# A change to a kernel

A Trainium2 kernel in raw Bass. Each change is traced through the code before it is run; then its result is given, and at the end why.

## The inputs

From the reference program:

~~~python
kernel_name = 'mk_adaln_d1_jaxref_r8_3e5533'
~~~

The reference program's inputs, by name, type and shape:

~~~text
L0_attn_x: float32 [2, 1024, 128]
L0_attn_Wq: float32 [256, 128]
L0_attn_Wk: float32 [256, 128]
L0_attn_Wv: float32 [1024, 128]
L0_attn_Wk_enc: float32 [256, 128]
L0_attn_Wv_enc: float32 [1024, 128]
L0_attn_Wout: float32 [128, 1024]
L0_ffn_W1: float32 [8, 128, 512]
L0_ffn_b1: float32 [8, 512]
L0_ffn_W2: float32 [8, 512, 128]
L0_ffn_b2: float32 [8, 128]
L0_ffn_Wr: float32 [128, 8]
L0_ffn_br: float32 [8]
L0_c: float32 [2, 128]
L0_wmod: float32 [128, 768]
~~~

## The kernel

This version passes the check below. Parts that the changes do not touch are left out, as marked.

~~~python
from contextlib import ExitStack
import concourse.bass as bass
from concourse import mybir
F32 = mybir.dt.float32
F16 = mybir.dt.float16
BF16 = mybir.dt.bfloat16
ACT = mybir.ActivationFunctionType
ALU = mybir.AluOpType
AX = mybir.AxisListType
P = 128
B, N, D = 2, 1024, 128
H, FD, HD = 16, 16, 64
ENC = 64
E, PF = 8, 512
PT = PF // P
TILES = B * N // P
BT = N // P
PAIRS = H // 2
NP = B * PAIRS
CH = 4
CT = TILES // CH
VW = 130
VROW = (2 * BT + 1) * VW
EPS = 1e-12
LN_EPS = 1e-5
SQ_SCALE = 0.25 * 2.0 ** -0.5
SQ_BIAS = 2.0 ** -0.5
A_BUFS = 4
S_BUFS = 2
LAG = 3
def _units():
    first = lambda s: [(0, 512, s, 0, 0), (512, 384, s, 1, 128), (896, 128, s, 3, 384)]
    full = lambda s, j: [(0, 512, s, j, 512), (512, 512, s, j + 1, 512)]
    last = lambda s: [(0, 512, s, 4, 512), (512, 384, s, 5, 640), (896, 128, s, 7, 896)]
    mid = [(0, 256, 0, 2, 256), (256, 256, 0, 6, 768), (512, 256, 1, 2, 256), (768, 256, 1, 6, 768)]
    enc = [(0, 512, None, "enc", 0), (512, 512, None, "enc", 512)]
    return [enc, first(0), first(1), mid, full(0, 0), full(0, 2), last(0), full(1, 0), full(1, 2), last(1)]
UNITS = _units()
NU = len(UNITS)
MASKED = (1, 2, 3, 6, 9)
DONE_AFTER = {3: [(0, 0), (1, 0)], 6: [(0, 1)], 9: [(1, 1)]}
GROUPS = [(0, 0), (1, 0), (0, 1), (1, 1)]
def adaln_block(nc, x, wqkT, wvT, woT, w1, b1T, w2, b2, wr, br, cT, wmod, ident, half_count, before, out):
    ctx = ExitStack()
    with ctx:
        def sb(name, shape, dt):
            return ctx.enter_context(nc.sbuf_tensor(name, shape, dt))
        def sem(name):
            return ctx.enter_context(nc.semaphore(name))
        xs = sb("xs", [P, TILES, D], F32)
        hTf = sb("hTf", [P, TILES * P], F32)
        hh = sb("hh", [P, TILES * P], F16)
        hl = sb("hl", [P, TILES * P], F16)
        ch = sb("ch", [P, TILES * P], F16)
        cl = sb("cl", [P, TILES * P], F16)
        WA = 3 * 256 + 3 * 1024
        wah = sb("wah", [P, WA], F16)
        wal = sb("wal", [P, WA], F16)
        Q0, K0, KE0, V0, VE0, O0 = 0, 256, 512, 768, 768 + 1024, 768 + 2048
# ... lines 60 to 63 left out
        C = sb("C", [P, NP, BT, 2, HD + 1], F32)
# ... lines 65 to 67 left out
        def view(byte, shape, dt):
            n = 1
            for s in shape:
                n *= s
            size = n * (4 if dt == F32 else 2)
            a = arena[:, byte // 4:(byte + size) // 4]
            if dt != F32:
                a = a.bitcast(dt)
            if len(shape) > 1:
                names = "abcd"[:len(shape)]
                a = a.rearrange(f"p ({' '.join(names)}) -> p {' '.join(names)}",
                                **{n_: s for n_, s in zip(names, shape)})
            return a
# ... lines 81 to 85 left out
        plain = {n_: view(8192 * i, [B, 2, N], F16) for i, n_ in enumerate(("qh", "ql", "kh", "kl"))}
        A32 = [view(4096 * i, [1024], F32) for i in range(A_BUFS)]
        Alo = [view(16384 + 2048 * i, [1024], F16) for i in range(A_BUFS)]
        SLOT = 9088
        qS = [view(24576 + SLOT * i, [N], F16) for i in range(2)]
        kS = [view(24576 + SLOT * i + 2048, [N + P], F16) for i in range(2)]
        vS = [view(24576 + SLOT * i + 4352, [VROW], F16) for i in range(2)]
# ... lines 93 to 97 left out
        G = [view(8192 * i, [PT, 512], F32) for i in range(2)]
        Glo = [view(16384 + 4096 * i, [PT, 512], F16) for i in range(2)]
        acc = view(32768, [TILES, D], F32)
        kenc_sb = hTf[:, 0:N].bitcast(F16).rearrange("p (b c s g t) -> p b c s g t", b=B, c=2, s=2, g=2)
        kenc = [[[kenc_sb[:, b, part, s] for s in range(2)] for part in range(2)] for b in range(B)]
        vencst = sb("vencst", [P, B, PAIRS, VW], F16)
        stats = view(30720 + 1024, [TILES, 6], F32)
# ... lines 105 to 114 left out
        zr = sb("zr", [P, 2, H], F32)
        wrs = sb("wrs", [P, E], F32)
        brs = sb("brs", [P, E], F32)
        bef = view(45568, [E, E], F32)
        b1s = sb("b1s", [P, E, PT], F32)
        b2s = view(45056, [D], F32)
# ... lines 121 to 126 left out
        ps = ctx.enter_context(nc.psum_tensor("ps", [P, 8, 512], F32))
        Sb = [ps[:, 2 * i:2 * i + 2, :].rearrange("p a b -> p (a b)") for i in range(2)]
        sQ = nc.dram_tensor("scratch_q", [B, P, PAIRS, N], F16, kind="Internal").ap()
        sK = nc.dram_tensor("scratch_k", [B, P, PAIRS, N], F16, kind="Internal").ap()
        sKE = nc.dram_tensor("scratch_k_enc", [B, P, PAIRS, P], F16, kind="Internal").ap()
        sV = nc.dram_tensor("scratch_v", [NP, P, VROW], F16, kind="Internal").ap()
        ld_c = sem("c_loaded"); ld_x = sem("x_loaded"); ld_wa = sem("attn_weights_loaded")
# ... lines 134 to 138 left out
        setup_done = sem("setup_done"); kenc_zero = sem("kenc_zeroed"); pool_turn = sem("pool_turn")
        st_done = sem("bn_stats_done"); agg_done = sem("bn_aggr_done")
# ... lines 141 to 147 left out
        enc_ps = sem("enc_products"); enc_hi = sem("enc_hi"); enc_lo = sem("enc_lo")
        slot = [sem("slot0_loaded"), sem("slot1_loaded")]
# ... lines 150 to 152 left out
        y_free = sem("y_bank_free")
        z_done = sem("z_done"); an_done = sem("normalized"); at_ps = sem("attn_transposed")
        at_hi = sem("attnT_hi"); at_lo = sem("attnT_lo"); o_ps = sem("out_products"); g_done = sem("gated")
        x1_done = sem("x1_done")
# ... lines 157 to 161 left out
        prj_c = sem("running_sums_out"); count_done = sem("half_counts_in_C"); chain = sem("vector_chain"); z0 = sem("den_ready"); dn_free = sem("down_bank_free")
        TOTAL_PRJ = 5 * 4
        def part_at(name, c, g):
            return plain[name][:, bass.ds(c // 2, 1), g, bass.ds((c % 2) * 512, 512)].rearrange("p a t -> p (a t)")
        def sums_at(c, i, half):
            at = C[:, bass.ds((c // 2) * PAIRS + 4 * half, 4), bass.ds((c % 2) * CT + i, 1), :, 0:HD]
            return at.rearrange("p n a s e -> p (n a) s e")
        block = ctx.enter_context(nc.Block())
        @block.sync
        def _(sp):
            sp.dma_start(cs[:], cT).then_inc(ld_c, 16)
            sp.dma_start(wms, wmod).then_inc(ld_c, 16)
            for q in range(4):
                sp.dma_start(xs[:, CT * q:CT * q + CT, :],
                             x[CT * q:CT * q + CT].rearrange("t p d -> p t d")).then_inc(ld_x, 16)
            sp.dma_start(id32[:], ident).then_inc(ld_k, 16)
            sp.dma_start(wst[:, 0:V0], wqkT).then_inc(ld_wa, 16)
            sp.dma_start(wst[:, V0:O0], wvT).then_inc(ld_wa, 16)
            sp.dma_start(wst[:, O0:WA], woT).then_inc(ld_wa, 16)
            sp.dma_start(ffs, w1).then_inc(ld_w1, 16)
            for dst, src in ((hc[:], half_count), (wrs[:], wr), (b1s[:], b1T)):
# ... lines 183 to 186 left out
            def store_v(c):
                for i in range(CT):
                    sp.wait_ge(prj_out, 12 * c + 4 + 2 * (i + 1))
                    b, t = c // 2, CT * (c % 2) + i
                    sp.dma_start(sV[PAIRS * b:PAIRS * (b + 1), :, 2 * VW * t:2 * VW * (t + 1)].rearrange("n p v -> p n v"),
                                 vst[:, i % 2]).then_inc(v_stored[i % 2], 16)
            def store_stack(b):
                for name, dst, rows in (("qh", sQ, (0, 2)), ("ql", sQ, (1, 3)), ("kh", sK, (0, 1)), ("kl", sK, (2, 3))):
                    for s in range(2):
                        for r in rows:
                            to = dst[b, 64 * s + 16 * r:64 * s + 16 * r + 16].rearrange("i (k g) t -> k i (g t)", g=2)
                            sp.dma_start(to, plain[name][64 * s:64 * s + 64, b].rearrange("p g t -> p (g t)"))\
                              .then_inc(stacked[b], 16)
            def store_encoder(b):
                sp.wait_ge(enc_lo, 2 * b + 1)
                for part, rows in ((0, (0, 1)), (1, (2, 3))):
                    for s in range(2):
                        for r in rows:
                            to = sKE[b, 64 * s + 16 * r:64 * s + 16 * r + 16].rearrange("i (k g) t -> k i (g t)", g=2)
                            sp.dma_start(to, kenc[b][part][s][64 * s:64 * s + 64].rearrange("p g t -> p (g t)"))\
                              .then_inc(stacked[b], 16)
                sp.wait_ge(enc_lo, 2 * b + 2)
                sp.dma_start(sV[PAIRS * b:PAIRS * (b + 1), :, 2 * VW * BT:VROW].rearrange("n p v -> p n v"), vencst[:, b]).then_inc(stacked[b], 16)
            sp.sem_inc(v_stored[0], 16)
            sp.sem_inc(v_stored[1], 16)
            for c in range(CH):
                store_v(c)
                if c % 2:
                    store_stack(c // 2)
            store_encoder(0)
            store_encoder(1)
            def load(n, hf):
                for dst, src in ((qS[hf], sQ), (kS[hf][:, 0:N], sK), (kS[hf][:, N:N + P], sKE)):
                    at = src[bass.ds(n // PAIRS, 1), :, bass.ds(n % PAIRS, 1), :]
                    sp.dma_start(dst, at.rearrange("a p n t -> (a p) (n t)")).then_inc(slot[hf], 16)
                sp.dma_start(vS[hf], sV[bass.ds(n, 1)].rearrange("a p t -> (a p) t")).then_inc(slot[hf], 16)
            STACK = 16 * (16 + 8 + 1)
            for hf in range(2):
                sp.wait_ge(v_stored[hf], 16 * (TILES // 2 + 1))
            for b in range(B):
                sp.wait_ge(stacked[b], STACK)
            sp.wait_ge(ff_split, 4)
            load(0, 0)
            load(1, 1)
            sp.dma_start(bef, before).then_inc(ld_b2, 16)
            for q in range(4):
                sp.dma_start(b2s[32 * q:32 * q + E, :], b2).then_inc(ld_b2, 16)
# ... lines 234 to 242 left out
        def _(gp):
# ... lines 244 to 249 left out
            for n, (ready, hi, lo) in enumerate(((ld_w1, w1h[:].rearrange("p e f -> p (e f)"), w1l[:].rearrange("p e f -> p (e f)")),
                                                 (ld_w2, w2h[:].rearrange("p e a d -> p (e a d)"), w2l[:].rearrange("p e a d -> p (e a d)")))):
                gp.wait_ge(ready, 16)
                gp.tensor_scalar(hi, ffs, 1.0, 0.0, ALU.mult, ALU.add).then_inc(ff_split, 1)
                gp.wait_ge(ff_split, 2 * n + 1)
                gp.tensor_tensor(lo, ffs, hi, ALU.subtract).then_inc(ff_split, 1)
            gp.wait_ge(clo_done, B)
            gp.memset(hTf[:, 0:N], 0.0).then_inc(kenc_zero, 1)
            def tri(ap, blocks):
                return nc.gpsimd.affine_select(out=ap, in_=ap, compare_op=ALU.is_ge, fill=0.0, base=0,
                                               pattern=[[0, blocks], [1, P]], channel_multiplier=-1)
            def squared(it, k):
                gp.wait_ge(sq_done, it * (2 * NU) + (k + 1))
                gp.sem_inc(pool_turn, 1)
            with gp.Fori(0, NP // 2) as it:
# ... lines 265 to 277 left out
            gp.sem_inc(an_done, 2)
            with gp.Fori(0, BT) as t:
                for b in range(B):
                    gp.wait_ge(z_done, t * 2 + (b + 1))
                    src = C[:, PAIRS * b:PAIRS * (b + 1), bass.ds(t, 1), :, 0:HD].rearrange("p n a s e -> p (n a) s e")
                    zz = zr[:, b, :].rearrange("p (n s) -> p n s", s=2)[:, :, :, None].to_broadcast([P, PAIRS, 2, HD])
                    gp.wait_ge(at_ps, t * 2 + (b + 1))
                    gp.sem_inc(pool_turn, 1)
                    gp.tensor_tensor(an[b].rearrange("p (n s) e -> p n s e", s=2), src, zz, ALU.mult).then_inc(an_done, 1)
        @block.scalar
        def _(act):
            act.wait_ge(ld_c, 32)
            nc.scalar.activation(scT[:], cs[:], ACT.Silu).then_inc(silu_done, 1)
            def stddev(k):
                act.wait_ge(var_done, k)
                nc.scalar.activation(rs[:, 1, :], rs[:, 0, :], ACT.Sqrt).then_inc(std_done, 1)
            def hidden_hi(k):
                with act.Fori(0, CH) as c:
                    act.wait_ge(hTf_done, CH * k + c + 1)
                    nc.scalar.activation(hh[:, bass.ds(c * 512, 512)], hTf[:, bass.ds(c * 512, 512)], ACT.Copy).then_inc(hh_done, 1)
# ... lines 298 to 301 left out
            for b in range(B):
                act.wait_ge(scan_done, b + 1)
                nc.scalar.activation(ch[:, N * b:N * b + N], cums, ACT.Copy, scale=0.5).then_inc(chi_done, 1)
            act.wait_ge(setup_done, 1)
            act.wait_ge(clo_done, B)
            act.wait_ge(count_done, 1)
            act.sem_inc(prj_c, 8)
            with act.Fori(0, CH) as c:
                for u in range(TOTAL_PRJ):
# ... lines 311 to 321 left out
                    else:
                        i, half = (u - 12) // 2, u % 2
                        nc.scalar.activation(sums_at(c, i, half), bank.rearrange("p (a s e) -> p a s e", a=4, s=2),
                                             ACT.Copy).then_inc(prj_c, 1)
            act.wait_ge(kenc_zero, 1)
            for b in range(B):
                act.wait_ge(enc_ps, 2 * b + 1)
                for s in range(2):
                    nc.scalar.activation(kenc_sb[:, b, 0, s, :, 64 * s:64 * s + 64],
                                         ps[:, 4, 0:128].rearrange("p (g t) -> p g t", g=2), ACT.Copy).then_inc(enc_hi, 1)
                act.wait_ge(enc_ps, 2 * b + 2)
                for s in range(2):
                    nc.scalar.activation(vencst[64 * s:64 * s + 64, b, :, 0:HD],
                                         ps[64 * s:64 * s + 64, 5, :].rearrange("p (a e) -> p a e", e=HD), ACT.Copy).then_inc(enc_hi, 1)
            nc.scalar.preload_act_table(ACT.Square)
            with act.Fori(0, NP // 2) as it:
                for k in range(2 * NU):
                    act.wait_ge(s_ready, it * (2 * NU) + (k + 1))
                    act.wait_ge(av_done, it * (2 * NU) + (k + 1))
                    nc.scalar.activation(A32[k % A_BUFS], Sb[k % S_BUFS], ACT.Square, bias=sqb[:, 0:1],
# ... lines 342 to 362 left out
        def _(v):
            step = [0]
            def link(ins):
                step[0] += 1
                ins.then_inc(chain, 1)
                v.wait_ge(chain, step[0])
            v.wait_ge(silu_done, 1)
            nc.vector.tensor_copy(scb, scT[:, :, None].to_broadcast([P, B, P])).then_inc(scb_done, 1)
            def statistics(k):
                if k == 0:
                    v.wait_ge(ld_x, 16 * CH)
                for t in range(TILES):
                    nc.vector.bn_stats(stats[:, t, :], xs[:, t, :]).then_inc(st_done, 1)
                for t in range(TILES):
                    v.wait_ge(st_done, TILES * k + t + 1)
                    nc.vector.bn_aggr(mv[:, t, :], stats[:, t, :]).then_inc(agg_done, 1)
                v.wait_ge(agg_done, TILES * (k + 1))
                nc.vector.tensor_scalar(rs[:, 0, :], mv[:, :, 1], LN_EPS, None, ALU.add).then_inc(var_done, 1)
                v.wait_ge(var_done, k + 1)
                v.wait_ge(std_done, k + 1)
                link(nc.vector.reciprocal(rs[:, 2, :], rs[:, 1, :]))
                link(nc.vector.tensor_tensor(rs[:, 3, :], rs[:, 2, :], rs[:, 2, :], ALU.mult))
                link(nc.vector.tensor_tensor(rs[:, 3, :], rs[:, 3, :], rs[:, 0, :], ALU.mult))
                link(nc.vector.tensor_scalar(rs[:, 3, :], rs[:, 3, :], -0.5, 1.5, ALU.mult, ALU.add))
                link(nc.vector.tensor_tensor(rs[:, 2, :], rs[:, 2, :], rs[:, 3, :], ALU.mult))
            def normalise(k, dst):
                for t in range(TILES):
                    last = nc.vector.tensor_scalar(dst[:, t, :], xs[:, t, :], mv[:, t, 0:1], rs[:, 2, t:t + 1],
                                                   ALU.subtract, ALU.mult)
                    if t % CT == CT - 1:
                        last.then_inc(xn_done, 1)
            def modulate(k):
                for c in range(CH):
                    v.wait_ge(tr_done, CH * k + c + 1)
                    b = c // 2
                    nc.vector.tensor_scalar(hTf[:, 512 * c:512 * c + 512], ps[:, 4 + c % 2, :],
                                            modT[:, 2 * k + 1, b:b + 1], modT[:, 2 * k, b:b + 1],
                                            ALU.mult, ALU.add).then_inc(hTf_done, 1)
            def hidden_lo(k):
                with v.Fori(0, CH) as c:
                    v.wait_ge(hh_done, CH * k + c + 1)
                    nc.vector.tensor_tensor(hl[:, bass.ds(c * 512, 512)], hTf[:, bass.ds(c * 512, 512)],
                                            hh[:, bass.ds(c * 512, 512)], ALU.subtract).then_inc(hl_done, 1)
# ... lines 406 to 423 left out
            for b in range(B):
# ... lines 425 to 427 left out
                nc.vector.tensor_tensor_scan(cums, hTf[:, N * b:N * b + N], hTf[:, N * b:N * b + N], 0.0,
                                             ALU.add, ALU.bypass).then_inc(scan_done, 1)
                v.wait_ge(chi_done, b + 1)
                nc.vector.scalar_tensor_tensor(out=cl[:, N * b:N * b + N], in0=cums, scalar=0.5,
                                               in1=ch[:, N * b:N * b + N], op0=ALU.mult, op1=ALU.subtract).then_inc(clo_done, 1)
            v.wait_ge(ld_k, 16 * 5)
            for n in range(NP):
                last = nc.vector.tensor_copy(C[:, n, :, :, HD], hc[:, :, None].to_broadcast([P, BT, 2]))
            last.then_inc(count_done, 1)
            v.wait_ge(setup_done, 1)
            with v.Fori(0, CH) as c:
                for u in range(12):
# ... lines 440 to 445 left out
                    elif u < 12:
# ... lines 447 to 449 left out
                        nc.vector.tensor_tensor(pair[:, :, :, HD + 1:2 * HD + 1], bank.rearrange("p (a s e) -> p a s e", a=4, s=2),
                                                pair[:, :, :, 0:HD], ALU.subtract).then_inc(prj_out, 1)
            for b in range(B):
                v.wait_ge(enc_hi, 4 * b + 2)
                for s in range(2):
                    last = nc.vector.tensor_tensor(kenc_sb[:, b, 1, s, :, 64 * s:64 * s + 64],
                                                   ps[:, 4, 0:128].rearrange("p (g t) -> p g t", g=2),
                                                   kenc_sb[:, b, 0, s, :, 64 * s:64 * s + 64], ALU.subtract)
                last.then_inc(enc_lo, 1)
                v.wait_ge(enc_hi, 4 * b + 4)
                for s in range(2):
                    last = nc.vector.tensor_tensor(vencst[64 * s:64 * s + 64, b, :, HD + 1:2 * HD + 1],
                                                   ps[64 * s:64 * s + 64, 5, :].rearrange("p (a e) -> p a e", e=HD),
                                                   vencst[64 * s:64 * s + 64, b, :, 0:HD], ALU.subtract)
                last.then_inc(enc_lo, 1)
            def low(it, k):
                if k % NU in MASKED or k % NU == 0:
                    n = sum(1 for j in range(k + 1) if j % NU in MASKED or j % NU == 0)
                    v.wait_ge(mk_done, it * (2 * (len(MASKED) + 1)) + n)
                else:
                    v.wait_ge(sq_done, it * (2 * NU) + (k + 1))
                a = A32[k % A_BUFS]
                hi = a.bitcast(BF16).rearrange("p (n two) -> p n two", two=2)[:, :, 1]
                nc.vector.tensor_tensor(Alo[k % A_BUFS], a, hi, ALU.subtract).then_inc(lo_done, 1)
            def evacuate(it, k):
                hf = k // NU
                v.wait_ge(av_done, it * (2 * NU) + (k + 1 + A_BUFS))
                for s, half in DONE_AFTER[k % NU]:
                    acc_c = C[:, bass.ds(it * 2 + hf, 1), 4 * half:4 * half + 4, s, :].rearrange("p a t e -> p (a t) e")
                    y = ps[:, 4 + 2 * s + half, 0:4 * (HD + 1)].rearrange("p (t e) -> p t e", t=4)
                    nc.vector.tensor_tensor(acc_c, y, acc_c, ALU.add).then_inc(y_free, 1)
# ... lines 481 to 489 left out
            with v.Fori(0, BT) as t:
                for b in range(B):
                    den = C[:, PAIRS * b:PAIRS * (b + 1), bass.ds(t, 1), :, HD].rearrange("p n a s -> p (n a) s")
                    if b == 0:
                        v.wait_ge(y_free, 4 * NP + 4)
                    v.wait_ge(an_done, t * 2 + (b + 1))
                    nc.vector.tensor_scalar(zr[:, b, :].rearrange("p (n s) -> p n s", s=2), den, EPS, None, ALU.add).then_inc(z0, 1)
                    v.wait_ge(z0, t * 2 + (b + 1))
                    nc.vector.reciprocal(zr[:, b, :], zr[:, b, :]).then_inc(z_done, 1)
                for b in range(B):
                    v.wait_ge(at_hi, t * 2 + (b + 1))
                    nc.vector.tensor_tensor(aTl[b].rearrange("p a t -> p (a t)"), Sb[b], aTh[b].rearrange("p a t -> p (a t)"),
                                            ALU.subtract).then_inc(at_lo, 1)
                for b in range(B):
                    xt = xs[:, bass.ds(t + BT * b, 1), :].rearrange("p a d -> p (a d)")
                    v.wait_ge(o_ps, t * 2 + (b + 1) + 2)
                    nc.vector.tensor_tensor(tmp[b], ps[:, 4 + b, 0:D], gate[:, b, :], ALU.mult).then_inc(g_done, 1)
                    v.wait_ge(g_done, t * 2 + (b + 1) + 2)
                    nc.vector.tensor_tensor(xt, xt, tmp[b], ALU.add).then_inc(x1_done, 1)
            v.wait_ge(x1_done, TILES)
            statistics(1)
# ... lines 511 to 547 left out
                def accumulate(e):
                    v.wait_ge(dn_ps, c * E + (e + 1) + 2)
                    v.wait_ge(dn_free, c * E + (e + 2))
                    for i in range(CT):
                        at = acc[:, bass.ds(c * CT + i, 1), :].rearrange("p a d -> p (a d)")
                        last = nc.vector.scalar_tensor_tensor(
                            out=at, in0=ps[:, 4 + e % 2, i * D:(i + 1) * D],
                            scalar=wts[:, bass.ds(c * CT + i, 1), e:e + 1].rearrange("p a b -> p (a b)"),
                            in1=at, op0=ALU.mult, op1=ALU.add)
                    last.then_inc(dn_free, 1)
# ... lines 558 to 573 left out
        def _(pe):
            mm = nc.tensor.matmul
            def three(dst, sh, sl, mh, ml):
                mm(dst, sh, mh, start=True, stop=False)
                mm(dst, sh, ml, start=False, stop=False)
                return mm(dst, sl, mh, start=False, stop=True)
            def transposes(k, src):
                for c in range(CH):
                    pe.wait_ge(xn_done, CH * k + c + 1)
                    if c >= 2:
                        pe.wait_ge(hTf_done, CH * k + c - 1)
                    for i in range(CT):
                        last = nc.tensor.transpose(ps[:, 4 + c % 2, i * P:(i + 1) * P], src[:, CT * c + i, :], id32[:])
                    last.then_inc(tr_done, 1)
# ... lines 588 to 599 left out
            pe.wait_ge(wa_lo, 1)
            pe.wait_ge(hl_done, CH)
            pe.wait_ge(clo_done, B)
            with pe.Fori(0, CH) as c:
                for u in range(TOTAL_PRJ):
                    if u < 4:
                        pe.wait_ge(prj_c, c * 8 + (u + 5))
                    elif u < 16:
                        pe.wait_ge(prj_out, c * 12 + (u - 3))
# ... lines 609 to 621 left out
            for b in range(B):
                if b:
                    pe.wait_ge(enc_lo, 2 * b - 1)
                t = slice(N * b, N * b + ENC)
                for g in range(2):
                    w = slice(KE0 + P * g, KE0 + P * (g + 1))
                    last = three(ps[:, 4, ENC * g:ENC * (g + 1)], wah[:, w], wal[:, w], hh[:, t], hl[:, t])
                last.then_inc(enc_ps, 1)
                if b:
                    pe.wait_ge(enc_lo, 2 * b)
                for s in range(2):
                    w = slice(VE0 + 512 * s, VE0 + 512 * (s + 1))
                    last = three(ps[64 * s:64 * s + 64, 5, :], hh[:, t], hl[:, t], wah[:, w], wal[:, w])
                last.then_inc(enc_ps, 1)
            def scores(it, k):
                hf, unit = (k // NU) % 2, UNITS[k % NU]
                if k % NU == 0:
                    pe.wait_ge(slot[hf], it * 64 + 64 * (1 + k // (2 * NU)))
                if k >= S_BUFS:
                    pe.wait_ge(sq_done, it * (2 * NU) + (k + 1 - S_BUFS))
                for off, w, s, j, q0 in unit:
                    rows = slice(0, P) if j == "enc" else slice(64 * s, 64 * s + 64)
                    cols = slice(N, N + P) if j == "enc" else slice(P * j, P * (j + 1))
                    last = mm(Sb[k % S_BUFS][:, off:off + w], kS[hf][rows, cols], qS[hf][rows, q0:q0 + w], start=True, stop=True)
                last.then_inc(s_ready, 1)
            def products(hf, k, blocks, first):
                a = A32[k % A_BUFS]
                hi = a.bitcast(BF16).rearrange("p (n two) -> p n two", two=2)[:, :, 1]
                for n, (off, s, j, i) in enumerate(blocks):
                    y = ps[:, 4 + 2 * s + i // 4, (i % 4) * (HD + 1):(i % 4 + 1) * (HD + 1)]
                    rows = slice(64 * s, 64 * s + 64) if j == "enc" else slice(0, P)
                    t = 2 * VW * BT if j == "enc" else VW * (2 * j + s)
                    vv = vS[hf][rows, t:t + VW]
                    one = dict(start=False, stop=True, skip_group_check=True)
                    mm(y, hi[rows, off:off + P], vv[:, 0:HD + 1], start=first and n == 0, stop=True, skip_group_check=True)
                    mm(y[:, 0:HD], hi[rows, off:off + P], vv[:, HD + 1:2 * HD + 1], **one)
                    last = mm(y, Alo[k % A_BUFS][rows, off:off + P], vv[:, 0:HD + 1], **one)
                return last
            def weighted(it, k):
                hf, kk = k // NU, k % NU
                pe.wait_ge(lo_done, it * (2 * NU) + (k + 1))
                if kk == 0:
                    for n, (s, half) in enumerate(GROUPS[:3]):
                        pe.wait_ge(y_free, it * 8 + (4 * hf + n + 1))
                        products(hf, k, [(512 * half + P * m, s, "enc", 4 * half + m) for m in range(4)], True)
                    return
                blocks = [(off + P * m, s, j, q0 // P + m) for off, w, s, j, q0 in UNITS[kk] for m in range(w // P)]
                last = products(hf, k, blocks, False)
                if kk == 1:
                    s, half = GROUPS[3]
                    pe.wait_ge(y_free, it * 8 + (4 * hf + 4))
                    last = products(hf, k - 1, [(512 * half + P * m, s, "enc", 4 * half + m) for m in range(4)], True)
                last.then_inc(av_done, 2 if kk == 1 else 1)
            pe.sem_inc(av_done, A_BUFS)
            for k in range(LAG):
# ... lines 677 to 687 left out
            with pe.Fori(0, BT) as t:
                for b in range(B):
                    pe.wait_ge(an_done, t * 2 + (b + 1) + 2)
# ... lines 691 to 723 left out
                def up(e):
                    for pt in range(PT):
                        pe.wait_ge(g_ok, c * (E * PT) + (e * PT + pt + 1))
                        w = slice(P * pt, P * (pt + 1))
                        three(ps[:, pt, :], w1h[:, e, w], w1l[:, e, w], hh[:, bass.ds(c * 512, 512)],
                              hl[:, bass.ds(c * 512, 512)]).then_inc(up_ps, 1)
                def down(e):
                    pe.wait_ge(dn_free, c * E + (e + 1))
                    pe.wait_ge(glo, c * (2 * E) + (2 * e + 2))
                    hi = G[e % 2].bitcast(BF16).rearrange("p a (n two) -> p a n two", two=2)[:, :, :, 1]
                    for i in range(CT):
                        bank, t = ps[:, 4 + e % 2, i * D:(i + 1) * D], slice(P * i, P * (i + 1))
                        for pt in range(PT):
                            mm(bank, hi[:, pt, t], w2h[:, e, pt, :], start=pt == 0, stop=False)
                            mm(bank, hi[:, pt, t], w2l[:, e, pt, :], start=False, stop=False)
                            last = mm(bank, Glo[e % 2][:, pt, t], w2h[:, e, pt, :], start=False, stop=pt == PT - 1)
                    last.then_inc(dn_ps, 1)
# ... lines 741 to 745 left out
def kernel(L0_attn_x, L0_attn_Wq, L0_attn_Wk, L0_attn_Wv, L0_attn_Wk_enc, L0_attn_Wv_enc, L0_attn_Wout,
# ... lines 747 to 751 left out
    def groups(w):
        return a(w).reshape(4, 2, 2, FD, D).transpose(4, 1, 2, 0, 3).reshape(D, 256)
# ... lines 754 to 775 left out
    for name, value in arrays.items():
        feed[name + "_dram"] = np.ascontiguousarray(value)
        args[name] = nc.dram_tensor(name + "_dram", value.shape, F32, kind="ExternalInput").ap()
    out = nc.dram_tensor("out_dram", (TILES, P, D), F32, kind="ExternalOutput").ap()
# ... lines 780 to 783 left out
~~~

## The check

Each version is built for the chip and then run in the instruction-level simulator with its race detector on. The run must end, and the outputs must be finite and agree with the reference within bounds. A version can fail by a data race, a semaphore race, a deadlock, NaN or inf, wrong values, a read of memory that it has not written, or a refusal by the build. The simulator fills memory that was never written with NaN and refuses most reads of bytes that still belong to an earlier tile.

## Change 1, to the kernel above

~~~diff
--- before.py
+++ after.py
@@ -20,7 +20,7 @@
 CH = 4
 CT = TILES // CH
 VW = 130
-VROW = (2 * BT + 1) * VW
+VROW = 2 * (BT + 1) * VW
 EPS = 1e-12
 LN_EPS = 1e-5
 SQ_SCALE = 0.25 * 2.0 ** -0.5
@@ -86,10 +86,11 @@
         plain = {n_: view(8192 * i, [B, 2, N], F16) for i, n_ in enumerate(("qh", "ql", "kh", "kl"))}
         A32 = [view(4096 * i, [1024], F32) for i in range(A_BUFS)]
         Alo = [view(16384 + 2048 * i, [1024], F16) for i in range(A_BUFS)]
-        SLOT = 9088
-        qS = [view(24576 + SLOT * i, [N], F16) for i in range(2)]
-        kS = [view(24576 + SLOT * i + 2048, [N + P], F16) for i in range(2)]
-        vS = [view(24576 + SLOT * i + 4352, [VROW], F16) for i in range(2)]
+        SLOT = 2 * (N + 2 * N + P + VROW)
+        SLOT0 = 49152 - 1024 - 2 * SLOT
+        qS = [view(SLOT0 + SLOT * i, [N], F16) for i in range(2)]
+        kS = [view(SLOT0 + SLOT * i + 2 * N, [2 * N + P], F16) for i in range(2)]
+        vS = [view(SLOT0 + SLOT * i + 2 * (3 * N + P), [VROW], F16) for i in range(2)]
         an = [view(4096 * i, [H, HD], F32) for i in range(2)]
         aTh = [view(8192 + 2048 * i, [PAIRS, P], F16) for i in range(2)]
         aTl = [view(12288 + 2048 * i, [PAIRS, P], F16) for i in range(2)]
@@ -101,7 +102,7 @@
         kenc_sb = hTf[:, 0:N].bitcast(F16).rearrange("p (b c s g t) -> p b c s g t", b=B, c=2, s=2, g=2)
         kenc = [[[kenc_sb[:, b, part, s] for s in range(2)] for part in range(2)] for b in range(B)]
         vencst = sb("vencst", [P, B, PAIRS, VW], F16)
-        stats = view(30720 + 1024, [TILES, 6], F32)
+        stats = view(31744, [TILES, 6], F32)
         mv = sb("mv", [P, TILES, 2], F32)
         rs = sb("rs", [P, 4, TILES], F32)
         cs = sb("cs", [P, B], F32)
@@ -112,12 +113,12 @@
         gtmp = view(8192 + WA * 4 + 6 * D * 4, [4, P], F32)
         hc = sb("hc", [P, BT], F32)
         sqb = sb("sqb", [P, 1], F32)
-        zr = sb("zr", [P, 2, H], F32)
+        zr = view(18432, [NP, BT, 2], F32)
         wrs = sb("wrs", [P, E], F32)
         brs = sb("brs", [P, E], F32)
-        bef = view(45568, [E, E], F32)
+        bef = view(48640, [E, E], F32)
         b1s = sb("b1s", [P, E, PT], F32)
-        b2s = view(45056, [D], F32)
+        b2s = view(48128, [D], F32)
         sco = view(0, [TILES, E], F32)
         rk = view(512, [TILES, E], F32)
         cmp2 = arena[:, 4096:4096 + 2048].rearrange("p (a b c) -> p a b c", a=2 * TILES, b=E)
@@ -130,13 +131,13 @@
         sK = nc.dram_tensor("scratch_k", [B, P, PAIRS, N], F16, kind="Internal").ap()
         sKE = nc.dram_tensor("scratch_k_enc", [B, P, PAIRS, P], F16, kind="Internal").ap()
         sV = nc.dram_tensor("scratch_v", [NP, P, VROW], F16, kind="Internal").ap()
-        ld_c = sem("c_loaded"); ld_x = sem("x_loaded"); ld_wa = sem("attn_weights_loaded")
+        ld_c = sem("c_loaded"); ld_x = [sem(f"x_loaded{q}") for q in range(CH)]; ld_wa = sem("attn_weights_loaded")
         ld_w1 = sem("w1_loaded"); ld_w2 = sem("w2_loaded"); ld_k = sem("consts_loaded"); ld_b2 = sem("b2_loaded")
         silu_done = sem("silu_done"); scb_done = sem("silu_broadcast")
         mod_ps = sem("mod_products"); mod_done = sem("mod_evacuated")
         gate_step = sem("gate_step"); gate_done = sem("gate_done")
         wa_hi = sem("wa_hi"); wa_lo = sem("wa_lo"); ff_split = sem("ffn_split")
-        setup_done = sem("setup_done"); kenc_zero = sem("kenc_zeroed"); pool_turn = sem("pool_turn")
+        setup_done = sem("setup_done"); kenc_zero = sem("kenc_zeroed"); pool_turn = sem("pool_turn"); enc_stored = sem("encoder_stored"); slot_zeroed = sem("slots_zeroed")
         st_done = sem("bn_stats_done"); agg_done = sem("bn_aggr_done")
         var_done = sem("var_plus_eps"); std_done = sem("std_done"); rstd_step = sem("rstd_step")
         xn_done = sem("xn_done"); tr_done = sem("transposed"); hTf_done = sem("hTf_done")
@@ -173,7 +174,7 @@
             sp.dma_start(wms, wmod).then_inc(ld_c, 16)
             for q in range(4):
                 sp.dma_start(xs[:, CT * q:CT * q + CT, :],
-                             x[CT * q:CT * q + CT].rearrange("t p d -> p t d")).then_inc(ld_x, 16)
+                             x[CT * q:CT * q + CT].rearrange("t p d -> p t d")).then_inc(ld_x[q], 16)
             sp.dma_start(id32[:], ident).then_inc(ld_k, 16)
             sp.dma_start(wst[:, 0:V0], wqkT).then_inc(ld_wa, 16)
             sp.dma_start(wst[:, V0:O0], wvT).then_inc(ld_wa, 16)
@@ -190,13 +191,6 @@
                     b, t = c // 2, CT * (c % 2) + i
                     sp.dma_start(sV[PAIRS * b:PAIRS * (b + 1), :, 2 * VW * t:2 * VW * (t + 1)].rearrange("n p v -> p n v"),
                                  vst[:, i % 2]).then_inc(v_stored[i % 2], 16)
-            def store_stack(b):
-                for name, dst, rows in (("qh", sQ, (0, 2)), ("ql", sQ, (1, 3)), ("kh", sK, (0, 1)), ("kl", sK, (2, 3))):
-                    for s in range(2):
-                        for r in rows:
-                            to = dst[b, 64 * s + 16 * r:64 * s + 16 * r + 16].rearrange("i (k g) t -> k i (g t)", g=2)
-                            sp.dma_start(to, plain[name][64 * s:64 * s + 64, b].rearrange("p g t -> p (g t)"))\
-                              .then_inc(stacked[b], 16)
             def store_encoder(b):
                 sp.wait_ge(enc_lo, 2 * b + 1)
                 for part, rows in ((0, (0, 1)), (1, (2, 3))):
@@ -204,27 +198,33 @@
                         for r in rows:
                             to = sKE[b, 64 * s + 16 * r:64 * s + 16 * r + 16].rearrange("i (k g) t -> k i (g t)", g=2)
                             sp.dma_start(to, kenc[b][part][s][64 * s:64 * s + 64].rearrange("p g t -> p (g t)"))\
-                              .then_inc(stacked[b], 16)
+                              .then_inc(enc_stored, 16)
                 sp.wait_ge(enc_lo, 2 * b + 2)
-                sp.dma_start(sV[PAIRS * b:PAIRS * (b + 1), :, 2 * VW * BT:VROW].rearrange("n p v -> p n v"), vencst[:, b]).then_inc(stacked[b], 16)
+                for s in range(2):
+                    rows, col = slice(64 * s, 64 * s + 64), VW * (2 * BT + s)
+                    sp.dma_start(sV[PAIRS * b:PAIRS * (b + 1), rows, col:col + VW].rearrange("n p v -> p n v"),
+                                 vencst[rows, b]).then_inc(enc_stored, 16)
             sp.sem_inc(v_stored[0], 16)
             sp.sem_inc(v_stored[1], 16)
+            store_encoder(0)
+            store_encoder(1)
             for c in range(CH):
                 store_v(c)
-                if c % 2:
-                    store_stack(c // 2)
-            store_encoder(0)
-            store_encoder(1)
             def load(n, hf):
-                for dst, src in ((qS[hf], sQ), (kS[hf][:, 0:N], sK), (kS[hf][:, N:N + P], sKE)):
-                    at = src[bass.ds(n // PAIRS, 1), :, bass.ds(n % PAIRS, 1), :]
+                lo, hi, V2 = slice(0, 64), slice(64, P), 2 * VW * BT
+                for dst, src, rows in ((qS[hf], sQ, slice(0, P)), (kS[hf][lo, 0:N], sK, lo), (kS[hf][hi, N:2 * N], sK, hi),
+                                       (kS[hf][:, 2 * N:], sKE, slice(0, P))):
+                    at = src[bass.ds(n // PAIRS, 1), rows, bass.ds(n % PAIRS, 1), :]
                     sp.dma_start(dst, at.rearrange("a p n t -> (a p) (n t)")).then_inc(slot[hf], 16)
-                sp.dma_start(vS[hf], sV[bass.ds(n, 1)].rearrange("a p t -> (a p) t")).then_inc(slot[hf], 16)
-            STACK = 16 * (16 + 8 + 1)
+                for rows, c0, c1 in ((slice(0, P), 0, V2), (lo, V2, V2 + VW), (hi, V2 + VW, V2 + 2 * VW)):
+                    sp.dma_start(vS[hf][rows, c0:c1], sV[bass.ds(n, 1), rows, c0:c1].rearrange("a p t -> (a p) t"))\
+                      .then_inc(slot[hf], 16)
+            sp.wait_ge(enc_stored, 16 * B * (8 + 2))
+            sp.wait_ge(slot_zeroed, 1)
             for hf in range(2):
                 sp.wait_ge(v_stored[hf], 16 * (TILES // 2 + 1))
             for b in range(B):
-                sp.wait_ge(stacked[b], STACK)
+                sp.wait_ge(stacked[b], 16 * 16)
             sp.wait_ge(ff_split, 4)
             load(0, 0)
             load(1, 1)
@@ -255,6 +255,24 @@
                 gp.tensor_tensor(lo, ffs, hi, ALU.subtract).then_inc(ff_split, 1)
             gp.wait_ge(clo_done, B)
             gp.memset(hTf[:, 0:N], 0.0).then_inc(kenc_zero, 1)
+            def store_stack(b):
+                for name, dst, rows in (("qh", sQ, (0, 2)), ("ql", sQ, (1, 3)), ("kh", sK, (0, 1)), ("kl", sK, (2, 3))):
+                    for s in range(2):
+                        for r in rows:
+                            to = dst[b, 64 * s + 16 * r:64 * s + 16 * r + 16].rearrange("i (k g) t -> k i (g t)", g=2)
+                            gp.dma_start(to, plain[name][64 * s:64 * s + 64, b].rearrange("p g t -> p (g t)"))\
+                              .then_inc(stacked[b], 16)
+            for b in range(B):
+                gp.wait_ge(prj_out, 12 * (2 * b + 1) + 4)
+                store_stack(b)
+            for b in range(B):
+                gp.wait_ge(stacked[b], 16 * 16)
+            for hf in range(2):
+                gp.memset(kS[hf][64:P, 0:N], 0.0)
+                gp.memset(kS[hf][0:64, N:2 * N], 0.0)
+                gp.memset(vS[hf][64:P, 2 * VW * BT:2 * VW * BT + VW], 0.0)
+                last = gp.memset(vS[hf][0:64, 2 * VW * BT + VW:VROW], 0.0)
+            last.then_inc(slot_zeroed, 1)
             def tri(ap, blocks):
                 return nc.gpsimd.affine_select(out=ap, in_=ap, compare_op=ALU.is_ge, fill=0.0, base=0,
                                                pattern=[[0, blocks], [1, P]], channel_multiplier=-1)
@@ -275,12 +293,12 @@
                         squared(it, k)
                         tri(a.rearrange("p (b c) -> p b c", b=2)[:, :, 0:P], 2)
                         tri(a[:, 896:1024].rearrange("p (b c) -> p b c", b=1), 1).then_inc(mk_done, 1)
-            gp.sem_inc(an_done, 2)
+            gp.wait_ge(z_done, 1)
             with gp.Fori(0, BT) as t:
                 for b in range(B):
-                    gp.wait_ge(z_done, t * 2 + (b + 1))
                     src = C[:, PAIRS * b:PAIRS * (b + 1), bass.ds(t, 1), :, 0:HD].rearrange("p n a s e -> p (n a) s e")
-                    zz = zr[:, b, :].rearrange("p (n s) -> p n s", s=2)[:, :, :, None].to_broadcast([P, PAIRS, 2, HD])
+                    zz = zr[:, PAIRS * b:PAIRS * (b + 1), bass.ds(t, 1), :].rearrange("p n a s -> p (n a) s")[:, :, :, None]\
+                        .to_broadcast([P, PAIRS, 2, HD])
                     gp.wait_ge(at_ps, t * 2 + (b + 1))
                     gp.sem_inc(pool_turn, 1)
                     gp.tensor_tensor(an[b].rearrange("p (n s) e -> p n s e", s=2), src, zz, ALU.mult).then_inc(an_done, 1)
@@ -302,6 +320,16 @@
             for b in range(B):
                 act.wait_ge(scan_done, b + 1)
                 nc.scalar.activation(ch[:, N * b:N * b + N], cums, ACT.Copy, scale=0.5).then_inc(chi_done, 1)
+            act.wait_ge(kenc_zero, 1)
+            for b in range(B):
+                act.wait_ge(enc_ps, 2 * b + 1)
+                for s in range(2):
+                    nc.scalar.activation(kenc_sb[:, b, 0, s, :, 64 * s:64 * s + 64],
+                                         ps[:, 4, 0:128].rearrange("p (g t) -> p g t", g=2), ACT.Copy).then_inc(enc_hi, 1)
+                act.wait_ge(enc_ps, 2 * b + 2)
+                for s in range(2):
+                    nc.scalar.activation(vencst[64 * s:64 * s + 64, b, :, 0:HD],
+                                         ps[64 * s:64 * s + 64, 5, :].rearrange("p (a e) -> p a e", e=HD), ACT.Copy).then_inc(enc_hi, 1)
             act.wait_ge(setup_done, 1)
             act.wait_ge(clo_done, B)
             act.wait_ge(count_done, 1)
@@ -323,16 +351,6 @@
                         i, half = (u - 12) // 2, u % 2
                         nc.scalar.activation(sums_at(c, i, half), bank.rearrange("p (a s e) -> p a s e", a=4, s=2),
                                              ACT.Copy).then_inc(prj_c, 1)
-            act.wait_ge(kenc_zero, 1)
-            for b in range(B):
-                act.wait_ge(enc_ps, 2 * b + 1)
-                for s in range(2):
-                    nc.scalar.activation(kenc_sb[:, b, 0, s, :, 64 * s:64 * s + 64],
-                                         ps[:, 4, 0:128].rearrange("p (g t) -> p g t", g=2), ACT.Copy).then_inc(enc_hi, 1)
-                act.wait_ge(enc_ps, 2 * b + 2)
-                for s in range(2):
-                    nc.scalar.activation(vencst[64 * s:64 * s + 64, b, :, 0:HD],
-                                         ps[64 * s:64 * s + 64, 5, :].rearrange("p (a e) -> p a e", e=HD), ACT.Copy).then_inc(enc_hi, 1)
             nc.scalar.preload_act_table(ACT.Square)
             with act.Fori(0, NP // 2) as it:
                 for k in range(2 * NU):
@@ -370,9 +388,10 @@
             nc.vector.tensor_copy(scb, scT[:, :, None].to_broadcast([P, B, P])).then_inc(scb_done, 1)
             def statistics(k):
                 if k == 0:
-                    v.wait_ge(ld_x, 16 * CH)
-                for t in range(TILES):
-                    nc.vector.bn_stats(stats[:, t, :], xs[:, t, :]).then_inc(st_done, 1)
+                    for t in range(TILES):
+                        if t % CT == 0:
+                            v.wait_ge(ld_x[t // CT], 16)
+                        nc.vector.bn_stats(stats[:, t, :], xs[:, t, :]).then_inc(st_done, 1)
                 for t in range(TILES):
                     v.wait_ge(st_done, TILES * k + t + 1)
                     nc.vector.bn_aggr(mv[:, t, :], stats[:, t, :]).then_inc(agg_done, 1)
@@ -430,6 +449,19 @@
                 v.wait_ge(chi_done, b + 1)
                 nc.vector.scalar_tensor_tensor(out=cl[:, N * b:N * b + N], in0=cums, scalar=0.5,
                                                in1=ch[:, N * b:N * b + N], op0=ALU.mult, op1=ALU.subtract).then_inc(clo_done, 1)
+            for b in range(B):
+                v.wait_ge(enc_hi, 4 * b + 2)
+                for s in range(2):
+                    last = nc.vector.tensor_tensor(kenc_sb[:, b, 1, s, :, 64 * s:64 * s + 64],
+                                                   ps[:, 4, 0:128].rearrange("p (g t) -> p g t", g=2),
+                                                   kenc_sb[:, b, 0, s, :, 64 * s:64 * s + 64], ALU.subtract)
+                last.then_inc(enc_lo, 1)
+                v.wait_ge(enc_hi, 4 * b + 4)
+                for s in range(2):
+                    last = nc.vector.tensor_tensor(vencst[64 * s:64 * s + 64, b, :, HD + 1:2 * HD + 1],
+                                                   ps[64 * s:64 * s + 64, 5, :].rearrange("p (a e) -> p a e", e=HD),
+                                                   vencst[64 * s:64 * s + 64, b, :, 0:HD], ALU.subtract)
+                last.then_inc(enc_lo, 1)
             v.wait_ge(ld_k, 16 * 5)
             for n in range(NP):
                 last = nc.vector.tensor_copy(C[:, n, :, :, HD], hc[:, :, None].to_broadcast([P, BT, 2]))
@@ -449,19 +481,6 @@
                         pair = vst[:, i % 2, 4 * half:4 * half + 4].rearrange("p a (s v) -> p a s v", s=2)
                         nc.vector.tensor_tensor(pair[:, :, :, HD + 1:2 * HD + 1], bank.rearrange("p (a s e) -> p a s e", a=4, s=2),
                                                 pair[:, :, :, 0:HD], ALU.subtract).then_inc(prj_out, 1)
-            for b in range(B):
-                v.wait_ge(enc_hi, 4 * b + 2)
-                for s in range(2):
-                    last = nc.vector.tensor_tensor(kenc_sb[:, b, 1, s, :, 64 * s:64 * s + 64],
-                                                   ps[:, 4, 0:128].rearrange("p (g t) -> p g t", g=2),
-                                                   kenc_sb[:, b, 0, s, :, 64 * s:64 * s + 64], ALU.subtract)
-                last.then_inc(enc_lo, 1)
-                v.wait_ge(enc_hi, 4 * b + 4)
-                for s in range(2):
-                    last = nc.vector.tensor_tensor(vencst[64 * s:64 * s + 64, b, :, HD + 1:2 * HD + 1],
-                                                   ps[64 * s:64 * s + 64, 5, :].rearrange("p (a e) -> p a e", e=HD),
-                                                   vencst[64 * s:64 * s + 64, b, :, 0:HD], ALU.subtract)
-                last.then_inc(enc_lo, 1)
             def low(it, k):
                 if k % NU in MASKED or k % NU == 0:
                     n = sum(1 for j in range(k + 1) if j % NU in MASKED or j % NU == 0)
@@ -487,15 +506,11 @@
                 evacuate(it, 2 * NU - 1)
             v.sem_inc(at_lo, 2)
             v.sem_inc(g_done, 2)
+            v.wait_ge(y_free, 4 * NP + 4)
+            nc.vector.tensor_scalar(zr[:], C[:, :, :, :, HD], EPS, None, ALU.add).then_inc(z0, 1)
+            v.wait_ge(z0, 1)
+            nc.vector.reciprocal(zr[:], zr[:]).then_inc(z_done, 1)
             with v.Fori(0, BT) as t:
-                for b in range(B):
-                    den = C[:, PAIRS * b:PAIRS * (b + 1), bass.ds(t, 1), :, HD].rearrange("p n a s -> p (n a) s")
-                    if b == 0:
-                        v.wait_ge(y_free, 4 * NP + 4)
-                    v.wait_ge(an_done, t * 2 + (b + 1))
-                    nc.vector.tensor_scalar(zr[:, b, :].rearrange("p (n s) -> p n s", s=2), den, EPS, None, ALU.add).then_inc(z0, 1)
-                    v.wait_ge(z0, t * 2 + (b + 1))
-                    nc.vector.reciprocal(zr[:, b, :], zr[:, b, :]).then_inc(z_done, 1)
                 for b in range(B):
                     v.wait_ge(at_hi, t * 2 + (b + 1))
                     nc.vector.tensor_tensor(aTl[b].rearrange("p a t -> p (a t)"), Sb[b], aTh[b].rearrange("p a t -> p (a t)"),
@@ -506,7 +521,8 @@
                     nc.vector.tensor_tensor(tmp[b], ps[:, 4 + b, 0:D], gate[:, b, :], ALU.mult).then_inc(g_done, 1)
                     v.wait_ge(g_done, t * 2 + (b + 1) + 2)
                     nc.vector.tensor_tensor(xt, xt, tmp[b], ALU.add).then_inc(x1_done, 1)
-            v.wait_ge(x1_done, TILES)
+                    v.wait_ge(x1_done, t * 2 + (b + 1))
+                    nc.vector.bn_stats(stats[:, bass.ds(t + BT * b, 1), :].rearrange("p a d -> p (a d)"), xt).then_inc(st_done, 1)
             statistics(1)
             normalise(1, xn2)
             modulate(1)
@@ -600,6 +616,20 @@
             pe.wait_ge(wa_lo, 1)
             pe.wait_ge(hl_done, CH)
             pe.wait_ge(clo_done, B)
+            for b in range(B):
+                if b:
+                    pe.wait_ge(enc_lo, 2 * b - 1)
+                t = slice(N * b, N * b + ENC)
+                for g in range(2):
+                    w = slice(KE0 + P * g, KE0 + P * (g + 1))
+                    last = three(ps[:, 4, ENC * g:ENC * (g + 1)], wah[:, w], wal[:, w], hh[:, t], hl[:, t])
+                last.then_inc(enc_ps, 1)
+                if b:
+                    pe.wait_ge(enc_lo, 2 * b)
+                for s in range(2):
+                    w = slice(VE0 + 512 * s, VE0 + 512 * (s + 1))
+                    last = three(ps[64 * s:64 * s + 64, 5, :], hh[:, t], hl[:, t], wah[:, w], wal[:, w])
+                last.then_inc(enc_ps, 1)
             with pe.Fori(0, CH) as c:
                 for u in range(TOTAL_PRJ):
                     if u < 4:
@@ -619,43 +649,27 @@
                         last = three(bank, xh[:, bass.ds(c * 512 + P * i, P)], xl[:, bass.ds(c * 512 + P * i, P)],
                                      wah[:, w:w + 512], wal[:, w:w + 512])
                     last.then_inc(prj_ps, 1)
-            for b in range(B):
-                if b:
-                    pe.wait_ge(enc_lo, 2 * b - 1)
-                t = slice(N * b, N * b + ENC)
-                for g in range(2):
-                    w = slice(KE0 + P * g, KE0 + P * (g + 1))
-                    last = three(ps[:, 4, ENC * g:ENC * (g + 1)], wah[:, w], wal[:, w], hh[:, t], hl[:, t])
-                last.then_inc(enc_ps, 1)
-                if b:
-                    pe.wait_ge(enc_lo, 2 * b)
-                for s in range(2):
-                    w = slice(VE0 + 512 * s, VE0 + 512 * (s + 1))
-                    last = three(ps[64 * s:64 * s + 64, 5, :], hh[:, t], hl[:, t], wah[:, w], wal[:, w])
-                last.then_inc(enc_ps, 1)
             def scores(it, k):
                 hf, unit = (k // NU) % 2, UNITS[k % NU]
                 if k % NU == 0:
-                    pe.wait_ge(slot[hf], it * 64 + 64 * (1 + k // (2 * NU)))
+                    pe.wait_ge(slot[hf], it * 112 + 112 * (1 + k // (2 * NU)))
                 if k >= S_BUFS:
                     pe.wait_ge(sq_done, it * (2 * NU) + (k + 1 - S_BUFS))
                 for off, w, s, j, q0 in unit:
-                    rows = slice(0, P) if j == "enc" else slice(64 * s, 64 * s + 64)
-                    cols = slice(N, N + P) if j == "enc" else slice(P * j, P * (j + 1))
-                    last = mm(Sb[k % S_BUFS][:, off:off + w], kS[hf][rows, cols], qS[hf][rows, q0:q0 + w], start=True, stop=True)
+                    col = 2 * N if j == "enc" else N * s + P * j
+                    last = mm(Sb[k % S_BUFS][:, off:off + w], kS[hf][:, col:col + P], qS[hf][:, q0:q0 + w], start=True, stop=True)
                 last.then_inc(s_ready, 1)
             def products(hf, k, blocks, first):
                 a = A32[k % A_BUFS]
                 hi = a.bitcast(BF16).rearrange("p (n two) -> p n two", two=2)[:, :, 1]
                 for n, (off, s, j, i) in enumerate(blocks):
                     y = ps[:, 4 + 2 * s + i // 4, (i % 4) * (HD + 1):(i % 4 + 1) * (HD + 1)]
-                    rows = slice(64 * s, 64 * s + 64) if j == "enc" else slice(0, P)
-                    t = 2 * VW * BT if j == "enc" else VW * (2 * j + s)
-                    vv = vS[hf][rows, t:t + VW]
+                    t = VW * (2 * (BT if j == "enc" else j) + s)
+                    vv = vS[hf][:, t:t + VW]
                     one = dict(start=False, stop=True, skip_group_check=True)
-                    mm(y, hi[rows, off:off + P], vv[:, 0:HD + 1], start=first and n == 0, stop=True, skip_group_check=True)
-                    mm(y[:, 0:HD], hi[rows, off:off + P], vv[:, HD + 1:2 * HD + 1], **one)
-                    last = mm(y, Alo[k % A_BUFS][rows, off:off + P], vv[:, 0:HD + 1], **one)
+                    mm(y, hi[:, off:off + P], vv[:, 0:HD + 1], start=first and n == 0, stop=True, skip_group_check=True)
+                    mm(y[:, 0:HD], hi[:, off:off + P], vv[:, HD + 1:2 * HD + 1], **one)
+                    last = mm(y, Alo[k % A_BUFS][:, off:off + P], vv[:, 0:HD + 1], **one)
                 return last
             def weighted(it, k):
                 hf, kk = k // NU, k % NU
@@ -672,6 +686,7 @@
                     pe.wait_ge(y_free, it * 8 + (4 * hf + 4))
                     last = products(hf, k - 1, [(512 * half + P * m, s, "enc", 4 * half + m) for m in range(4)], True)
                 last.then_inc(av_done, 2 if kk == 1 else 1)
+            pe.wait_ge(prj_c, 8 * CH + 8)
             pe.sem_inc(av_done, A_BUFS)
             for k in range(LAG):
                 scores(0, k)
@@ -687,7 +702,7 @@
             pe.sem_inc(o_ps, 2)
             with pe.Fori(0, BT) as t:
                 for b in range(B):
-                    pe.wait_ge(an_done, t * 2 + (b + 1) + 2)
+                    pe.wait_ge(an_done, t * 2 + (b + 1))
                     pe.wait_ge(at_lo, t * 2 + (b + 1))
                     for p in range(PAIRS):
                         last = nc.tensor.transpose(Sb[b][:, P * p:P * (p + 1)],
~~~

### Trace

1. The hunks, in order.
   - VROW goes from 17·130 to 18·130 = 2340.
   - Slots are re-laid from SLOT0; kS has 2N+P columns, with a block per s.
   - stats is 31744, the same byte.
   - zr moves into the arena at 18432; bef and b2s move to 48640 and 48128.
   - ld_x becomes four semaphores; enc_stored and slot_zeroed are new.
   - Stack stores move from sync to gpsimd; encoder stores go first and write vencst by halves.
   - load issues 7 DMAs. gpsimd zeroes the off-halves of kS and vS.
   - The encoder block moves before the projections on scalar, vector and tensor.
   - Denominators are reciprocated once; an_done loses its +2.
   - bn_stats for k=1 moves into the output loop.
   - Scores and products use all 128 rows; PE gains `pe.wait_ge(prj_c, 8 * CH + 8)`.

2. Arena bytes. SLOT = 2·(1024+2048+128+2340) = 11080. SLOT0 = 48128−22160 = 25968. Slot 0 is 25968–37048 and slot 1 is 37048–48128. b2s takes 48128–48640 and bef 48640–48896. A32 and Alo end at 24576. All starts divide by 4. The arena's allocation is left out; the formula's 49152 is taken as its size. No printed overlap among live data arises here.

3. Do the memsets destroy live data? `gp.memset(kS[hf][64:P, 0:N], 0.0)` on slot 0 starts at 28016, inside kl (24576–32768). gpsimd first waits `prj_out, 12 * (2 * b + 1) + 4`, that is 16 and 40. The first four units of each chunk are q and k, so both batches' plain data are written by then. It then waits stacked[b] ≥ 256, and store_stack issues 4·2·2 = 16 DMAs of 16, so 256 is the full count. The Trainium skill's DMA page says only the full count means that the data has landed. The reads of plain are over. The positions of vst and ffs are left out. If ffs lies in this range, its last reader is gpsimd itself, each core on its own partitions, earlier in its stream, and the order comes from the chain `kenc_zero`, scalar's `enc_hi`, vector's `prj_out` and gpsimd's own wait for it.

4. Do the zeros cover exactly what load leaves? load writes kS lo 0:N, hi N:2N, and all rows of 2N:. The memsets write hi 0:N and lo N:2N. For vS, load writes columns 0:2080 in all rows, lo 2080:2210, hi 2210:2340; the memsets write the complements. Every byte that matmul reads is written, and reloads never touch the zeros. The zeroed half removes the other s from the sum, so K=128 gives the old value, including column HD.

5. Is the zeroing ordered before PE? Only the last memset carries `slot_zeroed`, on partitions 0–63, while the preceding one is on 64–127. The Trainium skill's GPSIMD page says completion needs all eight cores, idle cores still sending a dummy request, and each core goes through instructions in turn. So the increment covers the earlier ones. sync waits it, then loads; PE waits slot.

6. Counts on slot: 4+3 = 7 DMAs, 112 a load. `it * 112 + 112 * (1 + k // (2 * NU))` gives 112 at it=0 and 896 at it=7, equal to eight loads per half. enc_stored: 2·(8+2)·16 = 320, the whole total. The reload loop is left out, but its gating is unchanged by the diff.

7. Encoder first: is there a deadlock? gpsimd signals kenc_zero after clo_done=2; scalar needs enc_ps, and PE issues it after hl_done and clo_done. For b=1, PE waits enc_lo 1 and 2, which vector makes from enc_hi 2 and 4. sync waits enc_lo 1..4 before store_v; vst gets its two free credits before that. Vector reaches projections only after its encoder block. The chain advances without a cycle.

8. Was an ordering lost with `setup_done` for vencst? Scalar now writes it before `act.wait_ge(setup_done, 1)`. The kenc_zero increment comes late in gpsimd's stream. The setup memsets are left out; if they are on gpsimd, they precede it.

9. Banks 4 and 5: could a projection overwrite them while vector reads them? The bank expression is left out. The first units need prj_c ≥ 5, supplied by `act.sem_inc(prj_c, 8)`, after scalar's own encoder reads and after count_done. Vector signals count_done after its encoder subtractions, in program order, and the skill's PSUM page calls its queue strict FIFO. So either bank choice is safe. Transposes used 4 and 5 too: PE's hl_done=4 follows hh_done and hTf_done.

10. Projections to attention. The old encoder waits had separated scores from projection evacuation. prj_c totals 8+4·8 = 40, exactly the new wait 8·4+8. Vector's projection reads are covered because PE's unit 15 waited prj_out 48. Vector's evacuation into C waits av_done, which PE raises after that wait, so sums in C are ordered as well.

11. zr at 18432–19456 lies in Alo[1]. Vector waits y_free ≥ 68 before writing it; that follows the last products, so PE has finished with Alo. z0=1 separates the add from the in-place reciprocal. gpsimd waits z_done 1 for all 256 values, and no later printed write hits zr, so the removed an_done guard is unnecessary. `C[:, :, :, :, HD]` and zr are both [P,16,8,2]. PE's an_done waits become 1..16, matching 16 increments without the 2.

12. stats for k=1. Increments come in tile order 0,8,1,9,…,7,15, but statistics(1) waits 17, 18, … by tile. Can bn_aggr of tile 7 run at count 24 while its stats are the 15th event, count 31? Between that event and bn_aggr, vector waits `x1_done` = 16, made by a later instruction of the same FIFO engine, so event 15 is finished. Tile 15 waits 32, exactly its own. Each bn_stats follows a wait on its own x1_done, so xs is current. The removed x1_done 16 wait is reproduced by the last trip. stats bytes 31744–32128 lie in kS[0], dead after y_free 68.

13. Initial bn_stats wait `ld_x[t // CT]` ≥ 16, each semaphore with one DMA, so all 16 tiles are covered. kenc in hTf: enc_stored 320 is waited before the loads, so later modulation comes after those reads.

14. The operands are legal: gpsimd touches only SBUF and DRAM, its DMAs neither transpose nor cast, and K=128 matmuls start at partition 0. The riskiest new access is the zeroing over kl, closed by `gp.wait_ge(stacked[b], 16 * 16)`. No fault follows from the printed lines; the residual doubt is the hidden place of vst. The forecast is that the version passes.

Verdict before the run: it passes the check (chance of passing: 80 in 100).

### Result

The version passed the check.

## Why change 1 passed

A near version failed with a data race:

~~~text
PsumBankConflict: PSUM bank conflict (core 0): PE WRITE(ps) and the earlier Activation READ(ps) both use PSUM bank 0, partitions 0-31, and nothing orders them: the earlier instruction is Activation instruction #94 and engine PE is only synchronized with Activation instructions through #93.
Prior Instruction I-690 : ACT Activation out=[dt.float32@C_set:R[Activation_tmp_688][[16640, 128], [1040, 4], [65, 2], [1, 64]]] in=[dt.float32@ps_set:[[4096, 128], [1, 512]], 0, 1, 0] func=ActivationFunctionType.Copy  update:S[running_sums_out]++1
[cut]
~~~

From that version to this one:

~~~diff
--- before.py
+++ after.py
@@ -687,4 +687,5 @@
                     last = products(hf, k - 1, [(512 * half + P * m, s, "enc", 4 * half + m) for m in range(4)], True)
                 last.then_inc(av_done, 2 if kk == 1 else 1)
+            pe.wait_ge(prj_c, 8 * CH + 8)
             pe.sem_inc(av_done, A_BUFS)
             for k in range(LAG):
~~~

Scores for k = 0 and 1 write `Sb[0]` and `Sb[1]`, PSUM banks 0 to 3, and `if k >= S_BUFS` gives those two no `sq_done` wait. Scalar drains the running sums from PSUM into C with `.then_inc(prj_c, 1)`. In the kernel before the change, the encoder block came after the projections: scalar raised `enc_hi` after its last sum, vector answered with `enc_lo`, and PE waited on `enc_lo` for b = 1. That chain ordered the drains before the scores.

Moving the encoder block ahead of the projections removes it. The `slot` wait does not replace it: none of the printed waits before the first two loads counts scalar's sums. PE's printed `prj_c` wait reaches only 3·8 + 8 = 32.

The new `pe.wait_ge(prj_c, 8 * CH + 8)` needs 40, exactly 8 from `sem_inc` plus 4·8 drains. Without it, the message shows a PE write against Activation I-690, a Copy from bank 0 into C that updates `running_sums_out`; PE was synchronized only through #93 and the read is #94. The PE instruction is not named, likely an opening score. The rule comes from the message and the PSUM page: two engines on one bank and quadrant must be ordered. The passing run settles nothing about the chip.

The trace in hindsight. The forecast was right. Step 10 decided it: it saw that the old encoder waits had separated scores from the drains and that 8+4·8 = 40 equals the new wait.

Step 3 is false in "each core on its own partitions": for `gp.memset(kS[hf][64:P, 0:N], 0.0)` the cores are counted from start partition 64, so core 0 takes 64–79, which core 4 takes in an operand that starts at 0.

Step 3 also left the places of vst and ffs open, and took units 0–3 as q and k from left-out lines; step 8 left the engine of the setup memsets as a condition; step 2 took the arena size from a formula. The pass settles vst, ffs and arena space for the checker only.

To carry over. When a block is moved ahead of another phase, list the cross-engine waits that it supplied between its old neighbours, and check that the first PSUM writes of the next phase still wait for the full count of the previous phase's last reads.
